# A change to a kernel

A Trainium2 kernel in Tile. Each change is traced through the code before it is run; then its result is given, and at the end why.

## The inputs

From the reference program:

~~~python
kernel_name = 'mk_sandwich_d1_jaxref_r2_46a774'
_drawn_inputs = setup_inputs
def setup_inputs(seed: int=0):
    np.random.seed(seed)
    _w = jnp.asarray
    def _L0_attn_setup():
        import jax, jax.numpy as jnp
        import numpy as np
        from jax import lax
        B, T, D, H = (4, 2048, 512, 16)
        d = D // H
        key = jax.random.key(seed)
        k0, k1, k2, k3, k4 = jax.random.split(key, 5)
        s = 1.0 / np.sqrt(D)
        x = jax.random.normal(k0, (B, T, D), dtype=jnp.float32)
        Wv = jax.random.normal(k1, (D, D), dtype=jnp.float32) * s
        Wo = jax.random.normal(k2, (D, D), dtype=jnp.float32) * s
        Wg = jax.random.normal(k3, (H, D), dtype=jnp.float32) * s
        Wb = jax.random.normal(k4, (H, D), dtype=jnp.float32) * s
        return {'x': x, 'Wv': Wv, 'Wo': Wo, 'Wg': Wg, 'Wb': Wb}
    _L0_attn_in = _L0_attn_setup()
    def _L0_ffn_setup():
        import jax, jax.numpy as jnp
        import numpy as np
        LN_EPS = 0.001
        EPS = 1e-05
        QB = 128.0
        def ste_round(x):
            return x + jax.lax.stop_gradient(jnp.round(x) - x)
        key = jax.random.key(seed)
        k1, k2 = jax.random.split(key)
        x = jax.random.normal(k1, (4, 4096, 512), dtype=jnp.float32)
        weight = jax.random.normal(k2, (512, 512), dtype=jnp.float32) * 0.02
        ln_gamma = jnp.ones((512,), dtype=jnp.float32)
        ln_beta = jnp.zeros((512,), dtype=jnp.float32)
        return {'x': x, 'weight': weight, 'ln_gamma': ln_gamma, 'ln_beta': ln_beta}
    _L0_ffn_in = _L0_ffn_setup()
    _d = {'L0_attn_x': _L0_attn_in['x'], 'L0_attn_Wv': _L0_attn_in['Wv'], 'L0_attn_Wo': _L0_attn_in['Wo'], 'L0_attn_Wg': _L0_attn_in['Wg'], 'L0_attn_Wb': _L0_attn_in['Wb'], 'L0_ffn_weight': _L0_ffn_in['weight'], 'L0_ffn_ln_gamma': _L0_ffn_in['ln_gamma'], 'L0_ffn_ln_beta': _L0_ffn_in['ln_beta']}
    _x0 = _d['L0_attn_x']
    _d['L0_attn_x'] = jax.random.normal(jax.random.fold_in(jax.random.key(seed), 1), (4, 4096, 512), dtype=_x0.dtype)
    del _x0
    return _d
def setup_inputs(seed=0):
    import zlib
    import numpy as np
    out = dict(_drawn_inputs(seed))
    spreads = {'L0_ffn_ln_gamma': (1.0, 0.2), 'L0_ffn_ln_beta': (0.0, 0.1)}
    factors = {}
    for name, (base, spread) in spreads.items():
        noise = np.random.default_rng([zlib.crc32(name.encode()), seed]).standard_normal(out[name].shape)
        drawn = base * np.exp(spread * noise) if base else spread * noise
        out[name] = jnp.asarray(drawn.astype(out[name].dtype))
    for name, factor in factors.items():
        out[name] = (out[name] * factor).astype(out[name].dtype)
    return out
~~~

## The kernel

This version passes the check below. Lines that stand in the diff are not repeated here, as marked.

~~~python
from contextlib import ExitStack
import concourse.bass as bass
import concourse.tile as tile
from concourse import bass_isa, mybir
from concourse.masks import make_identity
from concourse._compat import with_exitstack
F32 = mybir.dt.float32
AF = mybir.ActivationFunctionType
ALU = mybir.AluOpType
AX = mybir.AxisListType
P = 128
AHEAD = 3
LN_EPS_OUTER = 1e-5
LN_EPS_FFN = 1e-3
EPS = 1e-5
QB = 128.0
ROUND = 12582912.0
@with_exitstack
def kernel_body(
    ctx: ExitStack,
    tc: tile.TileContext,
    x: bass.AP,
    wv: bass.AP,
    wo: bass.AP,
    wg: bass.AP,
    wb: bass.AP,
    wf: bass.AP,
    ln_g: bass.AP,
    ln_b: bass.AP,
    out: bass.AP,
):
    nc = tc.nc
    B, T, D = x.shape
# ... lines 34 to 56 stand in the diff
        nc.sync.dma_start(out=lng, in_=ln_g.rearrange("(k p) -> p k", p=P))
# ... lines 58 to 69 stand in the diff
        mv = pool.tile([P, 2], F32, tag="mv", name=f"mv_{name}")
        nc.vector.bn_aggr(mv, st)
# ... lines 72 to 86 stand in the diff
        with tc.tile_pool(name="raw", bufs=2) as rawp:
            for w, wt, n in ((wv, wvbT, "wv"), (wo, woT, "wo")):
                raw = rawp.tile([P, KC, D], F32, tag="raw", name=f"raw_{n}")
                nc.sync.dma_start(out=raw, in_=w.rearrange("(o p) i -> p o i", p=P))
                for k in range(KC):
                    ps = bank(f"ps_{n}_{k}")
                    for o in range(KC):
                        nc.tensor.transpose(
                            ps[:, o * P : (o + 1) * P], raw[:, o, k * P : (k + 1) * P], ident
                        )
                    nc.scalar.copy(wt[:, k, 0:D], ps)
            for w, wt, n in ((wg, wgT, "wg"), (wb, wvbT[:, :, D : D + H], "wb")):
                raw = rawp.tile([H, D], F32, tag="raw_s", name=f"raw_{n}")
                nc.sync.dma_start(out=raw, in_=w)
                ps = bank(f"ps_{n}")
                for k in range(KC):
                    nc.tensor.transpose(
# ... lines 104 to 368 stand in the diff
        wk = ph2.enter_context(tc.tile_pool(name="wk2", bufs=3))
        stat = ph2.enter_context(tc.tile_pool(name="stat2", bufs=6))
        wq = once.tile([P, KC, D], F32, name="wq")
        nc.sync.dma_start(out=wq, in_=wf.rearrange("(k p) u -> p k u", p=P))
        part = once.tile([P, 1], F32, name="part")
        nc.vector.tensor_reduce(
            part, wq.rearrange("p k u -> p (k u)"), AX.X, ALU.add, apply_absolute_value=True
        )
        beta = once.tile([P, 1], F32, name="beta")
        nc.gpsimd.partition_all_reduce(beta, part, P, bass_isa.ReduceOp.add)
        nc.vector.tensor_scalar_mul(beta, beta, 1.0 / (D * D))
        rbeta = once.tile([P, 1], F32, name="rbeta")
        nc.vector.tensor_scalar_add(rbeta, beta, EPS)
        nc.vector.reciprocal(rbeta, rbeta)
        nc.vector.tensor_scalar(wq, wq, rbeta, ROUND, ALU.mult, ALU.add)
        nc.vector.tensor_scalar(wq, wq, ROUND, 1.0, ALU.subtract, ALU.min)
        nc.vector.tensor_scalar_max(wq, wq, -1.0)
        gpart = once.tile([P, 1], F32, name="gpart")
        nc.vector.tensor_reduce(gpart, gmax, AX.X, ALU.max)
        gamma = once.tile([P, 1], F32, name="gamma")
        nc.gpsimd.partition_all_reduce(gamma, gpart, P, bass_isa.ReduceOp.max)
        qs = once.tile([P, 1], F32, name="qs")
        nc.vector.reciprocal(qs, gamma)
# ... lines 392 to 397 stand in the diff
            x1 = io.tile([P, D], F32, tag="x1", name=f"x1_{u}")
            nc.scalar.dma_start(out=x1, in_=x1_d[u])
# ... lines 400 to 410 stand in the diff
                nc.tensor.matmul(
# ... lines 412 to 424 stand in the diff
]
def kernel(**inputs):
    import numpy as _np
    import concourse.bacc as _bacc
    import concourse.tile as _tile
    from concourse import mybir as _mybir
    from concourse.bass_utils import run_bass_kernel_spmd as _run
    nc = _bacc.Bacc("TRN2", target_bir_lowering=False, num_devices=1)
    arrays, args = {}, []
    for name in _INS:
        a = _np.ascontiguousarray(inputs[name])
        arrays[f"in_{name}_dram"] = a
        args.append(nc.dram_tensor(f"in_{name}_dram", a.shape, _mybir.dt.from_np(a.dtype), kind="ExternalInput").ap())
    shape = tuple(inputs["L0_attn_x"].shape)
    args.append(nc.dram_tensor("out_0_dram", shape, _mybir.dt.float32, kind="ExternalOutput").ap())
    with _tile.TileContext(nc, schedule_with_timeline_sim=True) as tc:
        kernel_body(tc, *args)
    r = _run(nc, [arrays], core_ids=[0])
    return r.results[0]["out_0_dram"]
~~~

## The check

Each version is built for the chip and then run in the instruction-level simulator with its race detector on. The run must end, and the outputs must be finite and agree with the reference within bounds. A version can fail by a data race, a semaphore race, a deadlock, NaN or inf, wrong values, a read of memory that it has not written, or a refusal by the build. The simulator fills memory that was never written with NaN and refuses most reads of bytes that still belong to an earlier tile. Tile gives a tile its slot at its first write; tiles of one tag take their slots in the order in which the code first writes them, while other ready work may be reordered; a deadlock over slots is found when the kernel is built.

## Change 1, to the kernel above

~~~diff
--- before.py
+++ after.py
@@ -34,23 +34,25 @@
     H = wg.shape[0]
     DH = D // H
     KC = D // P
-    NCH = T // P
-    NT = B * NCH
+    NU = T // DH
     HQ = P // DH
     NQ = H // HQ
-    assert D == 512 and DH == 32 and T % P == 0 and B % 2 == 0
+    assert D == 512 and DH == 32 and HQ == B == 4 and T % (4 * DH) == 0
     const = ctx.enter_context(tc.tile_pool(name="const", bufs=1))
     dram = ctx.enter_context(tc.tile_pool(name="dram", bufs=1, space=bass.MemoryType.DRAM))
-    psum = ctx.enter_context(tc.tile_pool(name="psum", bufs=8, space=bass.MemoryType.PSUM))
-    x1_d = dram.tile([NT, P, D], F32, name="x1_d")
-    xn_d = dram.tile([NT, P, D], F32, name="xn_d")
+    psum = ctx.enter_context(tc.tile_pool(name="psum", bufs=4, space=bass.MemoryType.PSUM))
+    x1_d = dram.tile([NU, P, D], F32, name="x1_d")
+    xn_d = dram.tile([NU, P, D], F32, name="xn_d")
     def bank(name):
         return psum.tile([P, 512], F32, tag="bank", name=name)
+    def quad(name):
+        return psum.tile([P, 4, 512], F32, tag="quad", name=name, bufs=1)
     ident = const.tile([P, P], F32, name="ident")
     make_identity(nc, ident)
     mhalf = const.tile([P, H], F32, name="mhalf")
     nc.gpsimd.memset(mhalf, -0.5)
-    gmax = const.tile([P, NT], F32, name="gmax")
+    gmax = const.tile([P, NU], F32, name="gmax")
+    cst = const.tile([P, NU], F32, name="cst")
     lng = const.tile([P, KC], F32, name="lng")
     lnb = const.tile([P, KC], F32, name="lnb")
     with nc.allow_non_contiguous_dma(reason="two short vectors, once"):
@@ -58,12 +60,16 @@
         nc.sync.dma_start(out=lnb, in_=ln_b.rearrange("(k p) -> p k", p=P))
     def bcast(ap, shape, axis):
         return ap.unsqueeze(axis).to_broadcast(shape)
+    def quarters(b):
+        return slice(b * DH, (b + 1) * DH)
+    def power(pool, t, name):
+        r = pool.tile([P, 1], F32, tag="rstd", name=f"rstd_{name}")
+        nc.gpsimd.tensor_tensor(r, t, mhalf[:, 0:1], ALU.pow)
+        return r
     def rstd_of(pool, var, eps, name):
         t = pool.tile([P, 1], F32, tag="vpe", name=f"vpe_{name}")
         nc.gpsimd.tensor_scalar_add(t, var, eps)
-        r = pool.tile([P, 1], F32, tag="rstd", name=f"rstd_{name}")
-        nc.gpsimd.tensor_tensor(r, t, mhalf[:, 0:1], ALU.pow)
-        return r
+        return power(pool, t, name)
     def mean_var(pool, src, name):
         st = pool.tile([P, 6], F32, tag="st", name=f"st_{name}")
         nc.vector.bn_stats(st, src)
@@ -72,15 +78,16 @@
         return mv
     with ExitStack() as ph1:
         once = ph1.enter_context(tc.tile_pool(name="once", bufs=1))
-        upper = once.tile([P, P], F32, name="upper")
-        nc.gpsimd.memset(upper, 1.0)
-        nc.gpsimd.affine_select(
-            out=upper, in_=upper, compare_op=ALU.is_gt, fill=0.0,
-            base=0, pattern=[[1, P]], channel_multiplier=-1,
-        )
-        eye = once.tile([P, DH, DH], F32, name="eye")
-        nc.gpsimd.memset(eye, 0.0)
-        nc.gpsimd.memset(eye.rearrange("p t s -> p (t s)")[:, :: DH + 1], 1.0)
+        mneg = once.tile([P, DH], F32, name="mneg")
+        diag = once.tile([P, DH], F32, name="diag")
+        nc.gpsimd.memset(mneg, -1.0)
+        nc.gpsimd.memset(diag, 1.0)
+        for b in range(B):
+            s = quarters(b)
+            nc.gpsimd.affine_select(
+                out=mneg[s, :], in_=mneg[s, :], compare_op=ALU.is_gt, fill=0.0,
+                base=0, pattern=[[1, DH]], channel_multiplier=-1,
+            )
         wvbT = once.tile([P, KC, D + H], F32, name="wvbT")
         woT = once.tile([P, KC, D], F32, name="woT")
         wgT = once.tile([P, KC, H], F32, name="wgT")
@@ -104,265 +111,307 @@
                         ps[:, k * H : (k + 1) * H], raw[:, k * P : (k + 1) * P], ident[:H, :H]
                     )
                 nc.scalar.copy(wt, ps[:, : KC * H].rearrange("p (k h) -> p k h", k=KC))
-        state = []
-        for b in range(B):
-            s_ = once.tile([P, NQ, P], F32, name=f"state_{b}")
-            nc.vector.memset(s_, 0.0)
-            state.append(s_)
+        S = once.tile([P, B, NQ, P], F32, name="state")
+        nc.vector.memset(S, 0.0)
+        NBD = 3
+        tbds = []
+        for i in range(NBD):
+            t_ = once.tile([P, H, P], F32, name=f"tbd_{i}")
+            nc.gpsimd.memset(t_, 0.0)
+            tbds.append(t_)
         wk = ph1.enter_context(tc.tile_pool(name="wk", bufs=2))
-        stat = ph1.enter_context(tc.tile_pool(name="stat", bufs=8))
-        pairs = [(b, c) for b in range(0, B, 2) for c in range(NCH)]
-        NP = len(pairs)
-        cx = {}
-        def prep(p, i):
-            b, c = pairs[p][0] + i, pairs[p][1]
-            n = f"{b}_{c}"
-            my = cx[p, i] = {}
-            xt = wk.tile([P, D], F32, tag="x", name=f"x_{n}", bufs=9)
-            nc.sync.dma_start(out=xt, in_=x[b, c * P : (c + 1) * P, :])
-            my["x"] = xt
-            mv = mean_var(stat, xt, f"a{n}")
-            rs = rstd_of(stat, mv[:, 1:2], LN_EPS_OUTER, f"a{n}")
-            yield
-            h = wk.tile([P, D], F32, tag="r", name=f"h_{n}", bufs=7)
-            nc.vector.tensor_scalar(h, xt, mv[:, 0:1], rs, ALU.subtract, ALU.mult)
-            sq = wk.tile([P, D], F32, tag="sq", name=f"sq_{n}")
+        stat = ph1.enter_context(tc.tile_pool(name="stat", bufs=14))
+        cx = [{} for _ in range(NU)]
+        GU = 4
+        groups = {}
+        def prep(i):
+            my = cx[i]
+            xt = wk.tile([P, D], F32, tag="x", name=f"x_{i}")
+            for b in range(B):
+                nc.sync.dma_start(out=xt[quarters(b), :], in_=x[b, i * DH : (i + 1) * DH, :])
+            mv = mean_var(stat, xt, f"a{i}")
+            rs = rstd_of(stat, mv[:, 1:2], LN_EPS_OUTER, f"a{i}")
+            nb = stat.tile([P, 1], F32, tag="nb", name=f"nb_a{i}")
+            nc.gpsimd.tensor_scalar(nb, mv[:, 0:1], rs, -1.0, ALU.mult, ALU.mult)
+            yield
+            h = wk.tile([P, D], F32, tag="h", name=f"h_{i}", bufs=12)
+            my["h"] = h
+            nc.scalar.activation(h, xt, AF.Identity, bias=nb, scale=rs)
+            ps = bank(f"ps_hT_{i}")
+            for k in range(KC):
+                nc.tensor.transpose(ps[:, k * P : (k + 1) * P], h[:, k * P : (k + 1) * P], ident)
+            hT = wk.tile([P, KC, P], F32, tag="hT", name=f"hT_{i}", bufs=4)
+            hN = wk.tile([P, KC, P], F32, tag="hN", name=f"hN_{i}", bufs=4)
+            my["hT"], my["hN"] = hT, hN
+            nc.scalar.copy(hT.rearrange("p k t -> p (k t)"), ps)
+            by_seq = "p k (b t) -> p k b t"
+            nc.scalar.copy(
+                hN.rearrange(by_seq, b=B)[:, :, :, : DH - 1],
+                ps.rearrange("p (k b t) -> p k b t", k=KC, b=B)[:, :, :, 1:],
+            )
+            if i > 0:
+                nc.gpsimd.tensor_copy(
+                    cx[i - 1]["hN"].rearrange(by_seq, b=B)[:, :, :, DH - 1 :],
+                    hT.rearrange(by_seq, b=B)[:, :, :, 0:1],
+                )
+            if i == NU - 1:
+                nc.gpsimd.memset(hN.rearrange(by_seq, b=B)[:, :, :, DH - 1 :], 0.0)
+            yield
+            sq = wk.tile([P, D], F32, tag="sq", name=f"sq_{i}")
             nc.scalar.activation(sq, h, AF.Square)
-            ss = stat.tile([P, H], F32, tag="ss", name=f"ss_{n}")
+            ss = stat.tile([P, H], F32, tag="ss", name=f"ss_{i}")
             nc.vector.tensor_reduce(ss, sq.rearrange("p (h d) -> p h d", h=H), AX.X, ALU.add)
-            yield
-            ps = bank(f"ps_hT_{n}")
-            for k in range(KC):
-                nc.tensor.transpose(ps[:, k * P : (k + 1) * P], h[:, k * P : (k + 1) * P], ident)
-            hT = wk.tile([P, KC, P + 1], F32, tag="hT", name=f"hT_{n}", bufs=5)
-            nc.scalar.copy(hT[:, :, 0:P], ps.rearrange("p (k t) -> p k t", k=KC))
-            my["hT"] = hT
-            if c > 0:
-                nc.gpsimd.tensor_copy(cx[p - 1, i]["hT"][:, :, P : P + 1], hT[:, :, 0:1])
-            if c == NCH - 1:
-                nc.gpsimd.memset(hT[:, :, P : P + 1], 0.0)
-            my["prepped"] = True
-            yield
-            nc.vector.tensor_scalar_max(ss, ss, 1e-24)
-            rn = stat.tile([P, H], F32, tag="rn", name=f"rn_{n}")
+            nc.gpsimd.tensor_scalar_max(ss, ss, 1e-24)
+            rn = stat.tile([P, H], F32, tag="rn", name=f"rn_{i}")
             nc.gpsimd.tensor_tensor(rn, ss, mhalf, ALU.pow)
-            h3 = h.rearrange("p (h d) -> p h d", h=H)
-            nc.gpsimd.tensor_tensor(h3, h3, bcast(rn, [P, H, DH], 2), ALU.mult)
-            my["r"] = h
-        def grams(p, i):
-            b, c = pairs[p][0] + i, pairs[p][1]
-            n = f"{b}_{c}"
-            my = cx[p, i]
-            r = my["r"]
-            ps = bank(f"ps_rT_{n}")
+            nrm = stat.tile([P, H], F32, tag="nrm", name=f"nrm_{i}")
+            nc.gpsimd.tensor_tensor(nrm, ss, rn, ALU.mult)
+            my["rn"], my["nrm"] = rn, nrm
+            yield
+        def grams(i):
+            my = cx[i]
+            hT, rn, nrm = my["hT"], my["rn"], my["nrm"]
+            half = D // 2
+            HH = H // 2
+            v = wk.tile([P, D], F32, tag="v", name=f"v_{i}", bufs=11)
+            my["v"] = v
+            ps1 = bank(f"ps_v1_{i}")
+            for k in range(KC):
+                nc.tensor.matmul(
+                    ps1[:, : half + H], lhsT=my["hN"][:, k, :], rhs=wvbT[:, k, half:],
+                    start=(k == 0), stop=(k == KC - 1),
+                )
+            for k in range(KC):
+                nc.tensor.matmul(
+                    ps1[:, half + H : half + 2 * H], lhsT=hT[:, k, :], rhs=wgT[:, k, :],
+                    start=(k == 0), stop=(k == KC - 1),
+                )
+            gb = stat.tile([P, 2, H], F32, tag="gb", name=f"gb_{i}")
+            nc.scalar.activation(
+                gb, ps1[:, half : half + 2 * H].rearrange("p (a h) -> p a h", a=2), AF.Sigmoid
+            )
+            nc.vector.tensor_tensor(
+                v[:, half:].rearrange("p (h d) -> p h d", h=HH),
+                ps1[:, :half].rearrange("p (h d) -> p h d", h=HH),
+                bcast(nrm[:, HH:], [P, HH, DH], 2), ALU.mult,
+            )
+            nc.gpsimd.tensor_tensor(gb, gb, bcast(rn, [P, 2, H], 1), ALU.mult)
+            bet = stat.tile([P, H], F32, tag="bet", name=f"bet_{i}")
+            nc.gpsimd.tensor_tensor(bet, gb[:, 0, :], rn, ALU.mult)
+            my["bet"], my["gr"] = bet, gb[:, 1, :]
+            mb = wk.tile([P, H, DH], F32, tag="mb", name=f"mb_{i}")
+            nc.gpsimd.tensor_tensor(
+                mb.rearrange("p (j q) t -> p j q t", j=HQ),
+                bcast(bet.rearrange("p (q j) -> p j q", j=HQ), [P, HQ, NQ, DH], 3),
+                mneg.unsqueeze(1).unsqueeze(1).to_broadcast([P, HQ, NQ, DH]), ALU.mult,
+            )
+            yield
+            ps0 = bank(f"ps_v0_{i}")
+            for k in range(KC):
+                nc.tensor.matmul(
+                    ps0[:, :half], lhsT=my["hN"][:, k, :], rhs=wvbT[:, k, :half],
+                    start=(k == 0), stop=(k == KC - 1),
+                )
+            nc.vector.tensor_tensor(
+                v[:, :half].rearrange("p (h d) -> p h d", h=HH),
+                ps0[:, :half].rearrange("p (h d) -> p h d", h=HH),
+                bcast(nrm[:, :HH], [P, HH, DH], 2), ALU.mult,
+            )
+            yield
+            g, u = divmod(i, GU)
+            pr_, w = divmod(u, 2)
+            if w == 0:
+                groups[g, pr_] = wk.tile(
+                    [P, 2, H, DH], F32, tag="nat", name=f"nat_{i}", bufs=3
+                )
+            nat = groups[g, pr_][:, w]
+            ps = quad(f"ps_gram_{i}")
             for q in range(NQ):
-                nc.tensor.transpose(ps[:, q * P : (q + 1) * P], r[:, q * P : (q + 1) * P], ident)
-            rT = wk.tile([P, NQ, P], F32, tag="rT", name=f"rT_{n}", bufs=4)
-            nc.scalar.copy(rT.rearrange("p q t -> p (q t)"), ps)
-            my["rT"] = rT
-            yield
-            at = wk.tile([P, H, P], F32, tag="at", name=f"at_{n}", bufs=4)
-            my["at"] = at
-            at_by = at.rearrange("p (q j) t -> p j q t", j=HQ)
-            for j0 in range(0, HQ, 2):
-                pss = [bank(f"ps_gram_{n}_{j0 + j}") for j in range(2)]
-                for q in range(NQ):
-                    for j in range(2):
-                        rows = slice((j0 + j) * DH, (j0 + j + 1) * DH)
-                        nc.tensor.matmul(
-                            pss[j][:, q * P : (q + 1) * P], lhsT=rT[rows, q, :],
-                            rhs=rT[rows, q, :], start=True, stop=True,
-                        )
-                for j in range(2):
-                    nc.vector.tensor_tensor(
-                        at_by[:, j0 + j, :, :], pss[j].rearrange("p (q t) -> p q t", q=NQ),
-                        bcast(upper, [P, NQ, P], 1), ALU.mult,
+                for j in range(HQ):
+                    rows = quarters(j)
+                    nc.tensor.matmul(
+                        ps[:, j, q * P : (q + 1) * P], lhsT=hT[rows, q, :],
+                        rhs=hT[rows, q, :], start=True, stop=True,
                     )
-                yield
-            while c + 1 < NCH and not cx[p + 1, i].get("prepped"):
-                yield
-            hT = my["hT"]
-            half = D // 2
-            v = wk.tile([P, D], F32, tag="v", name=f"v_{n}", bufs=4)
-            my["v"] = v
-            ps = bank(f"ps_v0_{n}")
-            for k in range(KC):
-                nc.tensor.matmul(
-                    ps[:, :half], lhsT=hT[:, k, 1 : P + 1], rhs=wvbT[:, k, :half],
-                    start=(k == 0), stop=(k == KC - 1),
-                )
-            nc.scalar.copy(v[:, :half], ps[:, :half])
-            ps = bank(f"ps_v1_{n}")
-            for k in range(KC):
-                nc.tensor.matmul(
-                    ps[:, : half + H], lhsT=hT[:, k, 1 : P + 1], rhs=wvbT[:, k, half:],
-                    start=(k == 0), stop=(k == KC - 1),
-                )
-            for k in range(KC):
-                nc.tensor.matmul(
-                    ps[:, half + H : half + 2 * H], lhsT=hT[:, k, 0:P], rhs=wgT[:, k, :],
-                    start=(k == 0), stop=(k == KC - 1),
-                )
-            nc.scalar.copy(v[:, half:], ps[:, :half])
-            gb = stat.tile([P, 2 * H], F32, tag="gb", name=f"gb_{n}")
-            nc.scalar.activation(gb, ps[:, half : half + 2 * H], AF.Sigmoid)
-            my["beta"], my["gate"] = gb[:, 0:H], gb[:, H : 2 * H]
-            nbeta = stat.tile([P, H], F32, tag="nbeta", name=f"nbeta_{n}")
-            nc.scalar.mul(nbeta, gb[:, 0:H], -1.0)
-            yield
-            if "nat" not in cx[p, 0]:
-                cx[p, 0]["nat"] = wk.tile([P, 2, H, DH], F32, tag="nat", name=f"nat_{p}")
-            nat = cx[p, 0]["nat"]
-            for k in range(P // DH):
-                s = slice(k * DH, (k + 1) * DH)
-                nc.gpsimd.tensor_tensor(
-                    nat[s, i, :, :], at[s, :, s], bcast(nbeta[s, :], [DH, H, DH], 2), ALU.mult
-                )
+            for b in range(B):
+                s = quarters(b)
+                nc.scalar.copy(
+                    nat[s].rearrange("p (j q) t -> p j q t", j=HQ),
+                    ps[s].rearrange("p j (q t) -> p j q t", q=NQ)[:, :, :, s],
+                )
+            nc.gpsimd.tensor_tensor(nat, nat, mb, ALU.mult)
             my["natted"] = True
-        def invert(p):
-            while not all(cx[p, i].get("natted") for i in range(2)):
-                yield
-            na = wk.tile([P, DH, DH], F32, tag="na", name=f"na_{p}")
-            nc.vector.transpose(na, cx[p, 0]["nat"].rearrange("p i h t -> p t (i h)"))
-            t = wk.tile([P, DH, DH], F32, tag="t", name=f"t_{p}")
-            nc.gpsimd.tensor_tensor(t, na, eye, ALU.add)
+            yield
+        def invert(g):
+            na = wk.tile([P, 2, DH, DH], F32, tag="na", name=f"na_{g}", bufs=1)
+            for a in range(2):
+                nc.vector.transpose(na[:, a], groups[g, a].rearrange("p u h t -> p t (u h)"))
+            nc.gpsimd.tensor_copy(
+                na.rearrange("p a t s -> p a (t s)")[:, :, :: DH + 1], bcast(diag, [P, 2, DH], 1)
+            )
             yield
             for s in range(1, DH - 1):
                 m = DH - 1 - s
-                pr = wk.tile([P, DH * DH // 4], F32, tag="pr", name=f"pr_{p}_{s}", bufs=3)
-                pr = pr[:, : m * s].rearrange("p (t n) -> p t n", n=s)
+                pr = wk.tile([P, 2 * (DH // 2) ** 2], F32, tag="pr", name=f"pr_{g}_{s}", bufs=3)
+                pr = pr[:, : 2 * m * s].rearrange("p (a t n) -> p a t n", a=2, n=s)
                 nc.vector.tensor_tensor(
-                    pr, bcast(na[:, s + 1 :, s], [P, m, s], 2), bcast(t[:, s, :s], [P, m, s], 1),
-                    ALU.mult,
-                )
-                nc.vector.tensor_tensor(t[:, s + 1 :, :s], t[:, s + 1 :, :s], pr, ALU.add)
-                if s % 3 == 0:
+                    pr, bcast(na[:, :, s + 1 :, s], [P, 2, m, s], 3),
+                    bcast(na[:, :, s, :s], [P, 2, m, s], 2), ALU.mult,
+                )
+                nc.vector.tensor_tensor(
+                    na[:, :, s + 1 :, :s], na[:, :, s + 1 :, :s], pr, ALU.add
+                )
+                if s % 2 == 0:
                     yield
-            q = wk.tile([P, 2, H, DH], F32, tag="q", name=f"q_{p}")
-            nc.vector.transpose(q.rearrange("p i h t -> p t (i h)"), t)
-            for i in range(2):
-                cx[p, i]["q"] = q[:, i, :, :]
-        def chain(p, i):
-            b, c = pairs[p][0] + i, pairs[p][1]
-            n = f"{b}_{c}"
-            my = cx[p, i]
-            S, rT, at, q, r = state[b], my["rT"], my["at"], my["q"], my["r"]
-            ps = bank(f"ps_rs_{n}")
-            for k in range(NQ):
-                nc.tensor.matmul(
-                    ps[:, k * P : (k + 1) * P], lhsT=rT[:, k, :], rhs=S[:, k, :],
-                    start=True, stop=True,
-                )
-            z = wk.tile([P, D], F32, tag="z", name=f"z_{n}")
-            nc.vector.tensor_tensor(z, my["v"], ps, ALU.subtract)
-            rs = wk.tile([P, D], F32, tag="rs", name=f"rs_{n}", bufs=4)
-            nc.scalar.copy(rs, ps)
-            yield
-            e = wk.tile([P, H, DH], F32, tag="e", name=f"e_{n}")
-            for k in range(P // DH):
-                s = slice(k * DH, (k + 1) * DH)
-                if k:
-                    ps = bank(f"ps_ae_{n}_{k}")
-                    for h in range(H):
+            for a in range(2):
+                q = wk.tile([P, 2, H, DH], F32, tag="q", name=f"q_{g}_{a}", bufs=3)
+                nc.vector.transpose(q.rearrange("p u h t -> p t (u h)"), na[:, a])
+                for w in range(2):
+                    cx[g * GU + 2 * a + w]["q"] = q[:, w]
+            yield
+        def apply(i):
+            my = cx[i]
+            h, v, q = my["h"], my["v"], my["q"]
+            tbd = tbds[i % NBD]
+            for b in range(B):
+                s = quarters(b)
+                nc.gpsimd.tensor_copy(tbd[s, :, s], q[s])
+            yield
+            psu = bank(f"ps_u_{i}")
+            psw = bank(f"ps_w_{i}")
+            for qq in range(NQ):
+                for src, ps in ((v, psu), (h, psw)):
+                    for j in range(HQ):
+                        hd = qq * HQ + j
                         nc.tensor.matmul(
-                            ps[s, h * DH : (h + 1) * DH], lhsT=at[: k * DH, h, s],
-                            rhs=e[: k * DH, h, :], start=True, stop=True,
+                            ps[quarters(j), qq * P : (qq + 1) * P],
+                            lhsT=src[:, hd * DH : (hd + 1) * DH], rhs=tbd[:, j * NQ + qq, :],
+                            start=True, stop=True,
                         )
-                    nc.vector.tensor_tensor(z[s, :], z[s, :], ps[s, :], ALU.subtract)
-                    yield
-                ps = bank(f"ps_tz_{n}_{k}")
-                for h in range(H):
-                    hs = slice(h * DH, (h + 1) * DH)
+            ut = wk.tile([P, NQ, P], F32, tag="ut", name=f"ut_{i}")
+            nc.scalar.copy(ut.rearrange("p q t -> p (q t)"), psu)
+            wt = wk.tile([P, NQ, P], F32, tag="wt", name=f"wt_{i}")
+            nc.scalar.mul(wt.rearrange("p q t -> p (q t)"), psw, -1.0)
+            my["ut"], my["wt"] = ut, wt
+            yield
+        def chain(i):
+            my = cx[i]
+            h, v, ut, wt = my["h"], my["v"], my["ut"], my["wt"]
+            ps = bank(f"ps_f_{i}")
+            for q in range(NQ):
+                nc.tensor.matmul(
+                    ps[:, q * P : (q + 1) * P], lhsT=ut[:, q, :], rhs=ident, is_transpose=True,
+                    start=(q == 0), stop=False, skip_group_check=True,
+                )
+            for q in range(NQ):
+                for b in range(B):
+                    s = quarters(b)
                     nc.tensor.matmul(
-                        ps[s, hs], lhsT=q[s, h, :], rhs=z[s, hs], start=True, stop=True
+                        ps[s, q * P : (q + 1) * P], lhsT=wt[:, q, s], rhs=S[:, b, q, :],
+                        start=False, stop=(q == NQ - 1), skip_group_check=True,
                     )
+            ps3 = ps.rearrange("p (h d) -> p h d", h=H)
+            if i < NU - 1:
+                e = wk.tile([P, D], F32, tag="e", name=f"e_{i}")
                 nc.vector.tensor_tensor(
-                    e[s, :, :], ps[s, :].rearrange("p (h d) -> p h d", h=H),
-                    bcast(my["beta"][s, :], [DH, H, DH], 2), ALU.mult,
-                )
-                yield
-            if c < NCH - 1:
-                ps = bank(f"ps_ds_{n}")
-                for k in range(NQ):
-                    nc.tensor.matmul(
-                        ps[:, k * P : (k + 1) * P], lhsT=r[:, k * P : (k + 1) * P],
-                        rhs=e[:, k * HQ : (k + 1) * HQ, :].rearrange("p h d -> p (h d)"),
-                        start=True, stop=True,
+                    e.rearrange("p (h d) -> p h d", h=H), ps3,
+                    bcast(my["bet"], [P, H, DH], 2), ALU.mult,
+                )
+            o = wk.tile([P, D], F32, tag="o", name=f"o_{i}")
+            nc.vector.tensor_tensor(o, v, ps, ALU.subtract)
+            if i < NU - 1:
+                psd = quad(f"ps_ds_{i}")
+                for q in range(NQ):
+                    for b in range(B):
+                        s = quarters(b)
+                        nc.tensor.matmul(
+                            psd[:, b, q * P : (q + 1) * P], lhsT=h[s, q * P : (q + 1) * P],
+                            rhs=e[s, q * P : (q + 1) * P], start=True, stop=True,
+                        )
+                for j in range(HQ):
+                    s = quarters(j)
+                    nc.vector.tensor_tensor(
+                        S[s, :, :, s], psd[s].rearrange("p b (q d) -> p b q d", q=NQ)[:, :, :, s],
+                        S[s, :, :, s], ALU.add,
                     )
-                for k in range(P // DH):
-                    s = slice(k * DH, (k + 1) * DH)
-                    nc.vector.tensor_tensor(
-                        S[s, :, s], ps[s, :].rearrange("p (q d) -> p q d", q=NQ)[:, :, s],
-                        S[s, :, s], ALU.add,
-                    )
-                yield
-            ps = bank(f"ps_o_{n}")
-            for h in range(H):
-                nc.tensor.matmul(
-                    ps[:, h * DH : (h + 1) * DH], lhsT=at[:, h, :], rhs=e[:, h, :],
-                    start=True, stop=True,
-                )
-            nc.vector.tensor_tensor(rs, rs, ps, ALU.add)
-            rs3 = rs.rearrange("p (h d) -> p h d", h=H)
-            nc.gpsimd.tensor_tensor(rs3, rs3, bcast(my["gate"], [P, H, DH], 2), ALU.mult)
-            my["o"] = rs
-        def post(p, i):
-            b, c = pairs[p][0] + i, pairs[p][1]
-            n = f"{b}_{c}"
-            u = b * NCH + c
-            my = cx[p, i]
+            o3 = o.rearrange("p (h d) -> p h d", h=H)
+            nc.gpsimd.tensor_tensor(o3, o3, bcast(my["gr"], [P, H, DH], 2), ALU.mult)
+            my["o"] = o
+            yield
+        def post(i):
+            my = cx[i]
             o = my["o"]
-            ps = bank(f"ps_oT_{n}")
+            ps = bank(f"ps_oT_{i}")
             for k in range(KC):
                 nc.tensor.transpose(ps[:, k * P : (k + 1) * P], o[:, k * P : (k + 1) * P], ident)
-            oT = wk.tile([P, KC, P], F32, tag="oT", name=f"oT_{n}")
+            oT = wk.tile([P, KC, P], F32, tag="oT", name=f"oT_{i}")
             nc.scalar.copy(oT.rearrange("p k t -> p (k t)"), ps)
-            yield
-            ps = bank(f"ps_wo_{n}")
+            xr = wk.tile([P, D], F32, tag="xr", name=f"xr_{i}")
+            for b in range(B):
+                nc.sync.dma_start(out=xr[quarters(b), :], in_=x[b, i * DH : (i + 1) * DH, :])
+            yield
+            ps = bank(f"ps_wo_{i}")
             for k in range(KC):
                 nc.tensor.matmul(
                     ps, lhsT=oT[:, k, :], rhs=woT[:, k, :], start=(k == 0), stop=(k == KC - 1)
                 )
-            y = wk.tile([P, D], F32, tag="y", name=f"y_{n}")
-            nc.scalar.copy(y, ps)
-            mv = mean_var(stat, y, f"b{n}")
-            rs = rstd_of(stat, mv[:, 1:2], LN_EPS_OUTER, f"b{n}")
-            yield
-            nc.vector.tensor_scalar(y, y, mv[:, 0:1], rs, ALU.subtract, ALU.mult)
-            x1 = my["x"]
-            nc.gpsimd.tensor_tensor(x1, x1, y, ALU.add)
-            nc.sync.dma_start(out=x1_d[u], in_=x1)
-            yield
-            mv = mean_var(stat, x1, f"c{n}")
-            rs = rstd_of(stat, mv[:, 1:2], LN_EPS_OUTER, f"c{n}")
-            yield
-            h = wk.tile([P, D], F32, tag="y", name=f"h2_{n}")
-            nc.vector.tensor_scalar(h, x1, mv[:, 0:1], rs, ALU.subtract, ALU.mult)
-            mv = mean_var(stat, h, f"d{n}")
-            rs = rstd_of(stat, mv[:, 1:2], LN_EPS_FFN, f"d{n}")
-            yield
-            h3 = wk.tile([P, D], F32, tag="h3", name=f"h3_{n}")
-            nc.vector.tensor_scalar(h3, h, mv[:, 0:1], rs, ALU.subtract, ALU.mult)
-            ps = bank(f"ps_xn_{n}")
+            mv = mean_var(stat, ps, f"b{i}")
+            rs = rstd_of(stat, mv[:, 1:2], LN_EPS_OUTER, f"b{i}")
+            nc.gpsimd.tensor_tensor(cst[:, i : i + 1], mv[:, 0:1], rs, ALU.mult)
+            x1 = wk.tile([P, D], F32, tag="x1", name=f"x1_{i}")
+            nc.vector.scalar_tensor_tensor(x1, ps, rs, xr, op0=ALU.mult, op1=ALU.add)
+            nc.sync.dma_start(out=x1_d[i], in_=x1)
+            yield
+            mv = mean_var(stat, x1, f"c{i}")
+            t = stat.tile([P, 1], F32, tag="vpe", name=f"vpe_c{i}")
+            nc.gpsimd.tensor_scalar(
+                t, mv[:, 1:2], 1.0 + LN_EPS_FFN, LN_EPS_OUTER * LN_EPS_FFN, ALU.mult, ALU.add
+            )
+            rs = power(stat, t, f"c{i}")
+            nb = stat.tile([P, 1], F32, tag="nb", name=f"nb_c{i}")
+            nc.gpsimd.tensor_scalar(nb, mv[:, 0:1], rs, -1.0, ALU.mult, ALU.mult)
+            h3 = wk.tile([P, D], F32, tag="h3", name=f"h3_{i}")
+            nc.scalar.activation(h3, x1, AF.Identity, bias=nb, scale=rs)
+            yield
+            ps = bank(f"ps_xn_{i}")
             for k in range(KC):
                 nc.tensor.transpose(ps[:, k * P : (k + 1) * P], h3[:, k * P : (k + 1) * P], ident)
-            xn = wk.tile([P, D], F32, tag="xn", name=f"xn_{n}")
+            xn = wk.tile([P, D], F32, tag="xn", name=f"xn_{i}")
             for k in range(KC):
                 nc.scalar.activation(
                     xn[:, k * P : (k + 1) * P], ps[:, k * P : (k + 1) * P], AF.Identity,
                     bias=lnb[:, k : k + 1], scale=lng[:, k : k + 1],
                 )
             nc.vector.tensor_reduce(
-                gmax[:, u : u + 1], xn, AX.X, ALU.max, apply_absolute_value=True
-            )
-            nc.sync.dma_start(out=xn_d[u], in_=xn)
-        for slot in range(-2, NP + 1):
-            todo = ((prep, slot + 2), (chain, slot), (grams, slot + 1), (post, slot - 1))
-            gens = [f(p, i) for f, p in todo if 0 <= p < NP for i in range(2)]
-            if 0 <= slot + 1 < NP:
-                gens.append(invert(slot + 1))
+                gmax[:, i : i + 1], xn, AX.X, ALU.max, apply_absolute_value=True
+            )
+            nc.sync.dma_start(out=xn_d[i], in_=xn)
+            yield
+        FAR = 2 * GU + 1
+        inv = None
+        for i in range(-FAR - 1, NU + 2):
+            gens = []
+            if 0 <= i < NU:
+                gens.append(chain(i))
+            if 0 <= i + 1 < NU:
+                gens.append(apply(i + 1))
+            if 0 <= i + FAR < NU:
+                gens.append(grams(i + FAR))
+            if 0 <= i - 1 < NU:
+                gens.append(post(i - 1))
+            if 0 <= i + FAR + 1 < NU:
+                gens.append(prep(i + FAR + 1))
+            g, late = divmod(i + GU + 1, GU)
+            if late == 0 and 0 <= g < NU // GU:
+                inv = invert(g)
+            last = late == GU - 1
             while gens:
                 gens = [g for g in gens if next(g, 0) is None]
+                if inv is not None and next(inv, 0) is not None:
+                    inv = None
+            while last and inv is not None:
+                if next(inv, 0) is not None:
+                    inv = None
     with ExitStack() as ph2:
         once = ph2.enter_context(tc.tile_pool(name="once2", bufs=1))
         io = ph2.enter_context(tc.tile_pool(name="io", bufs=2 * AHEAD))
@@ -392,6 +441,8 @@
         nc.vector.tensor_scalar_mul(qs, qs, QB)
         ys = once.tile([P, 1], F32, name="ys")
         nc.vector.tensor_scalar(ys, gamma, beta, 1.0 / QB, ALU.mult, ALU.mult)
+        ys2 = once.tile([P, 1], F32, name="ys2")
+        nc.vector.tensor_tensor(ys2, ys, ys, ALU.mult)
         def quantised(u):
             xq = io.tile([P, D], F32, tag="xq", name=f"xq_{u}")
             nc.sync.dma_start(out=xq, in_=xn_d[u])
@@ -400,11 +451,10 @@
             nc.vector.tensor_scalar(xq, xq, qs, QB - EPS, ALU.mult, ALU.min)
             nc.vector.tensor_scalar_max(xq, xq, -QB + EPS)
             return xq, x1
-        ahead = [quantised(u) for u in range(min(AHEAD, NT))]
-        for u in range(NT):
-            b, c = divmod(u, NCH)
+        ahead = [quantised(u) for u in range(min(AHEAD, NU))]
+        for u in range(NU):
             xq, x1 = ahead.pop(0)
-            if u + AHEAD < NT:
+            if u + AHEAD < NU:
                 ahead.append(quantised(u + AHEAD))
             ps = bank(f"ps_f_{u}")
             for k in range(KC):
@@ -412,13 +462,19 @@
                     ps, lhsT=xq[:, k * P : (k + 1) * P], rhs=wq[:, k, :],
                     start=(k == 0), stop=(k == KC - 1),
                 )
+            mv = mean_var(stat, ps, f"f{u}")
+            t = stat.tile([P, 1], F32, tag="vpe", name=f"vpe_f{u}")
+            nc.gpsimd.tensor_scalar(t, mv[:, 1:2], ys2, LN_EPS_OUTER, ALU.mult, ALU.add)
+            rs = power(stat, t, f"f{u}")
+            nc.gpsimd.tensor_tensor(rs, rs, ys, ALU.mult)
+            nb = stat.tile([P, 1], F32, tag="nb", name=f"nb_f{u}")
+            nc.gpsimd.tensor_scalar(nb, mv[:, 0:1], rs, cst[:, u : u + 1], ALU.mult, ALU.add)
+            nc.gpsimd.tensor_scalar_mul(nb, nb, -1.0)
             y = wk.tile([P, D], F32, tag="y", name=f"yf_{u}")
-            nc.scalar.activation(y, ps, AF.Identity, scale=ys)
-            mv = mean_var(stat, y, f"f{u}")
-            rs = rstd_of(stat, mv[:, 1:2], LN_EPS_OUTER, f"f{u}")
-            nc.vector.tensor_scalar(y, y, mv[:, 0:1], rs, ALU.subtract, ALU.mult)
-            nc.gpsimd.tensor_tensor(y, y, x1, ALU.add)
-            nc.sync.dma_start(out=out[b, c * P : (c + 1) * P, :], in_=y)
+            nc.scalar.activation(y, ps, AF.Identity, bias=nb, scale=rs)
+            nc.vector.tensor_tensor(y, y, x1, ALU.add)
+            for b in range(B):
+                nc.sync.dma_start(out=out[b, u * DH : (u + 1) * DH, :], in_=y[quarters(b), :])
 _INS = [
     "L0_attn_x", "L0_attn_Wv", "L0_attn_Wo", "L0_attn_Wg", "L0_attn_Wb",
     "L0_ffn_weight", "L0_ffn_ln_gamma", "L0_ffn_ln_beta",
~~~

### Trace

1. Hunks in order.
- Constants: `NU = 128` units of 32 steps × 4 sequences; `psum` goes to `bufs=4`; new tag `quad` [P,4,512], `bufs=1`; new `cst` [P,NU].
- Helpers `quarters`, `power`.
- `upper` and `eye` are replaced by `mneg` and `diag` [P,32].
- Phase 1 is rewritten: `S` [P,4,4,128], three `tbd` [P,16,128], `stat` at 14, stages `prep`, `grams`, `invert`, `apply`, `chain`, `post`, new driver with `FAR = 9`.
- `ys2` is added.
- The phase 2 loop runs to `NU`.
- The last norm is folded into one activation using `cst`; the output leaves by four DMAs.

2. PSUM. `bank` 4 × 1 bank plus `quad` 4 banks is 8 of 8. It fits.

3. SBUF, KiB per partition.
- `const`: about 1.6.
- `once`: `wvbT` 8.25, `woT` 8, `wgT` 0.25, masks 0.25, `S` 8, `tbd` 24; total 48.75.
- `wk`: x 4, h 24, hT 8, hN 8, sq 4, v 22, mb 4, nat 12, na 8, pr 6, q 12; ut, wt, e, o, oT, xr, x1, h3, xn at 4 each, 36; total 148.
- `stat` × 14, in bytes per slot: st, mv, vpe, rstd, nb at 32; ss, rn, nrm, bet at 64; gb 128; 544 × 14 is 7.4 KiB.
- The sum is about 205.8 against about 208, so it is added in bytes: const 512+64+512+512+32+32 = 1,664; once 49,920; wk 151,552; stat 7,616; total 210,752 against about 212,800. It fits by about 2,000 bytes, given 32-byte padding per partition. Pool `raw` (20 KiB) closes before `wk` opens.

4. Is the driver order sound? At trip i: `chain(i)`, `apply(i+1)`, `grams(i+9)`, `post(i-1)`, `prep(i+10)`.
- `grams(j)` reads `hN` column 31 in its first segment. `prep(j+1)` runs in the same trip, and its first segment holds only the load and the statistics, ending at `yield`.
- The copy `cx[i - 1]["hN"]...[:, :, :, DH - 1 :]` lies in prep's second segment.
- Trip -10: only `prep(0)`; it writes columns 0..30 of each sequence in `hN_0`.
- Trip -9, round 1: `gens` is [grams(0), prep(1)]. `grams(0)` first issues `lhsT=my["hN"][:, k, :]` into `ps1`, reading all 128 columns of `hN_0`. Columns 31, 63, 95 and 127 have no writer yet.
- Round 1 continues with `prep(1)` up to its first `yield`.
- Round 2: `grams(0)` issues the `ps0` matmuls on `hN_0`, still ahead of `prep(1)` in the list. Only then does `prep(1)` trace the GpSimd copy.
- The removed code held `while c + 1 < NCH and not cx[p + 1, i].get("prepped"): yield`, which guards against exactly this. The new `grams` has no such wait.

5. Recheck of the round mechanics. `next(g, 0) is None` advances each generator to one `yield` per round. `grams` stands before `prep` in `gens`. In `prep`, the first `yield` follows `nb`; the copy follows `hT` in segment two. Is `prep(i + FAR + 1)` really unit j+1 for `grams(i + FAR)`? At i = -9 they are `grams(0)` and `prep(1)`; at i = 50, `grams(59)` and `prep(60)`. At i = 118, `grams(127)` has no partner, and `prep(127)` memset its column at trip 117. So for j = 0..126 both reads are traced before the write. Tile's dependencies follow trace order, so the copy becomes a write after the reads and is ordered behind them. This gives no race. For `hN_0..3` the four fresh slots hold unwritten bytes in those columns; from `hN_4` on they hold an earlier tile's bytes, whose read the simulator refuses.

6. What follows on `hN_0`? The matmul reads never-written SBUF as its stationary operand. Column 31 of `lhsT` becomes output partition 31, likewise 63, 95 and 127. If the simulator refuses the read, it is an unwritten read. If it passes NaN on, `v` and `gb` carry NaN in those rows, and `hN_4` then meets the stale-tile refusal at trip -5, before any output in phase 2. Whether a NaN check fires on the way, the Trainium skill does not say.

7. Could the build refuse first?
- `grams` matmuls take `hT[rows, q, :]` at partitions 0/32/64/96, each row tile j in its own bank of `quad`. The Trainium skill, "TensorE: Matmul & The Clock Gate", allows tile positions at 0/32/64/96 matching the operand start partitions. `psd[:, b, ...]` is likewise one bank per row tile b.
- `apply` and `chain` write column tiles `ps[quarters(j), ...]`, in disjoint quadrants of one bank.
- GpSimd operands (`gb`, `nat`, `mb`, `q`, `tbd`, `o`, `cst`) are all SBUF. `nc.gpsimd.tensor_scalar(nb, mv, rs, cst[...])` has two fp32 pointer scalars.
- Each VectorE instruction has at most one PSUM tensor input: `x1 = ps*rs + xr`, `o = v - ps`, the `S` update. Two-SBUF-input instructions start at partition 0.
- `matmul(..., is_transpose=True, start=(q == 0), stop=False, skip_group_check=True)` is a new form; how the builder treats it is not in the printed lines.

8. Accumulation in `ps_f`. The first transpose clears the bits of the bank on four quadrants. Transposes q = 1..3 find clear bits and overwrite. The Trainium skill, "PSUM — Partial Sum Buffer", says an fp32 transpose sets the bits on its outputs, so the `start=False` matmuls with `wt` and `S` add. In `ps1` the second group's `start=True` comes after the first group has finished, and the data stays. Both close.

9. Slots.
- `h_j`: written at trip j-10, last read in `chain(j)`; 11 live, 12 slots.
- `v_j`: trips j-9 to j; 10 live, 11 slots.
- `gb`, `bet`: 10 live, 14 slots.
- `invert(g)` starts at trip 4g-5. `grams(4g+3)` ran at 4g-6, so both `nat` halves are written. It drains by trip 4g-2, and `apply(4g)` at 4g-1 finds `q`.
- `nat`: pair (g+1,0) starts at 4g-5 as the third slot; the transposes free group g in that trip.
- `q_{g}_1` is written at trip 4g-2 at the latest. It needs the slot of `q_{g-1}_0`, last read by `apply(4g-3)` at trip 4g-4. `invert` has about 17 segments and a trip has about four rounds, so it ends near 4g-2. No cycle shows.
- `quad` alternates between `chain` (round 1) and `grams` (round 3), each with its readers in the same segment.

10. Other first reads. `tbd` is zeroed once and only diagonal blocks are rewritten. `cst[:, i]` is written in `post(i)` for all 128 units before phase 2. Subtracting `cst` late is exact, since the middle norm removes a per-row constant. The `vpe_c` formula, var(1+e2) + e1·e2, matches two chained norms. `mneg[s, :]` depends on `affine_select` counting channels from the slice start, which the Trainium skill does not say; an error there would give wrong values only at the end.

11. Weighing. The read of the last column of each sequence in `hN` before `prep(j+1)` writes it is certain on every schedule, starting at `grams(0)`. Space fits narrowly and no build refusal is established. NaN reported on the way is the rival label. The forecast is a read of unwritten or stale memory.

Verdict before the run: it reads memory that it has not written, or goes out of bounds (chance of passing: 3 in 100).

### Result

The version read memory that it had not written, or went out of bounds.

~~~text
RuntimeError: Attempt to read data for sbuf tensor hN_0_201 (id: 33) accessed memory that's partially uninitialized
~~~

## Trying a fix

Step 4 found this. The message's `hN_0_201` is the tile named `hN_0`; 201 and id 33 are labels of the tool. "Partially uninitialized" fits columns 31, 63, 95 and 127, which `grams(0)` reads before `prep(1)` copies them. The wait removed by the change has to return.

~~~diff
--- before.py
+++ after.py
@@ -170,4 +170,6 @@
             yield
         def grams(i):
+            while i + 1 < NU and "hN" not in cx[i + 1]:
+                yield
             my = cx[i]
             hT, rn, nrm = my["hT"], my["rn"], my["nrm"]
~~~

`prep(j+1)` sets `hN` and issues the copy in one segment of the same trip, so the wait ends in round 3, behind the write. Unit 127 does not wait and has its memset. Trips grow from four rounds to six, so `invert(g)` ends in trip 4g-3, after `apply(4g-3)` released its `q` slot in trip 4g-4. No space is added. The transposes accumulated in `ps_f` and the sliced `affine_select` remain the untested risks. Chance of passing: 80 in 100.

The patched version passed the check.

The pass confirms that the wait closes the read. It also bears out the space, the slots, `ps_f` and the sliced `affine_select`. The patched version was not run on a chip.

The patch cures the fault, but it also delays in the trace the `wgT` and gram matmuls, which do not read `hN`. Starting `prep` one trip earlier is another place to mend.

Two counts are wrong:
- "from four rounds to six": `post` already made five from trip 1, and trip -10 and the trips from 118 on do not reach six.
- "ends in trip 4g-3": `invert(31)` ends at 4g-2.

## Why change 1 failed

The rule comes from the code and the order in which it is traced: a read traced before its writer gets no dependency on it. The kernel before the change was protected by its stage order: `prep` stood before `grams` in `todo` and traced the copy in its third segment, while `grams` read `hT` only in its fourth; `while c + 1 < NCH and not cx[p + 1, i].get("prepped"): yield` guarded that order.

A chip would be harmed too: by the code, four rows of `v` and of beta in units 0..126 would be computed from whatever bytes the slot held (not run).

The trace in hindsight. Step 4 decided it, running trips -10 and -9 by hand and naming the removed `prepped` wait; step 5 confirmed the order for j = 0..126.

Step 9 miscounts the rounds for `invert`: in the failing version "a trip has about four rounds" holds while `post` does not yet run, up to trip 0. Its conclusion, an end near 4g-2, is right. `post` has four yields, so a trip with `post` in it runs five rounds; the 17 yields and closing call of `invert` end at trip 4g-2.

Step 3 relied on a padding of 32 bytes per partition, and step 7 left the `is_transpose=True` matmul form to the builder. The run reached the simulator, so space and that form were accepted, and the patched version's pass bears out the values, with step 10's doubt about `affine_select`. Step 6's doubt is settled: the simulator refused the read on `hN_0` rather than passing NaN on.

To carry over. When a change reschedules interleaved generator stages or removes a wait flag, find every tile that a later unit completes, such as a halo column, and check by trip and round that its write is traced before the first read.
